# A change to a kernel

A Trainium2 kernel in raw Bass. Each change is traced through the code before it is run; then its result is given, and at the end why.

## The inputs

The reference program's inputs, by name, type and shape:

~~~text
r_dense_features: float32 [512, 128]
ids: int32 [512, 26]
tbl_0: float32 [1000, 128]
tbl_1: float32 [12500, 128]
tbl_2: float32 [1000, 128]
tbl_3: float32 [12500, 128]
tbl_4: float32 [1000, 128]
tbl_5: float32 [1250, 128]
tbl_6: float32 [12500, 128]
tbl_7: float32 [12500, 128]
tbl_8: float32 [125000, 128]
tbl_9: float32 [12500, 128]
tbl_10: float32 [12500, 128]
tbl_11: float32 [12500, 128]
tbl_12: float32 [1250, 128]
tbl_13: float32 [1000, 128]
tbl_14: float32 [1250, 128]
tbl_15: float32 [12500, 128]
tbl_16: float32 [1000, 128]
tbl_17: float32 [1000, 128]
tbl_18: float32 [12500, 128]
tbl_19: float32 [1250, 128]
tbl_20: float32 [1000, 128]
tbl_21: float32 [1000, 128]
tbl_22: float32 [1000, 128]
tbl_23: float32 [1000, 128]
tbl_24: float32 [1000, 128]
tbl_25: float32 [1000, 128]
W_top1: float32 [607, 512]
b_top1: float32 [512]
W_top2: float32 [512, 256]
b_top2: float32 [256]
W_top3: float32 [256, 1]
~~~

## The kernel

This version passes the check below.

~~~python
from contextlib import ExitStack
import concourse.bass as bass
from concourse import mybir
B = 512
D = 128
VOCAB = [1000, 12500, 1000, 12500, 1000, 1250, 12500, 12500, 125000, 12500, 12500, 12500, 1250, 1000,
         1250, 12500, 1000, 1000, 12500, 1250, 1000, 1000, 1000, 1000, 1000, 1000]
NT = len(VOCAB)
F = NT + 1
P = 128
T = B // P
QS = 32
SLOTS = P // 4
H1, H2 = 512, 256
N1, N2 = H1 // P, H2 // P
WARM = 4, 6
HOT_FROM = [0, 0, 0, 0, 0, 0, 0, 2, 2, 2]
HOT = len(HOT_FROM)
EARLY = HOT_FROM.count(0)
HOT_ROWS = min(VOCAB)
HR = 8
HP = HOT_ROWS // HR
HALVES = [slice(0, HR // 2), slice(HR // 2, HR)]
HA = HP // 16 * 16
STEPS = 3 * HR
RAWS = 3
LANDED = 32
SPREAD = [2, 4, 7, HOT]
HOT_TABLES = [i for i in range(NT) if VOCAB[i] == HOT_ROWS][:HOT]
TABLES = HOT_TABLES + [i for i in range(NT) if i not in HOT_TABLES]
FEATURES = [0] + [1 + i for i in TABLES]
FIRST_GATHERED = [sum(t >= start for start in HOT_FROM) for t in range(T)]
ROW0 = [sum(NT - FIRST_GATHERED[u] for u in range(t)) - FIRST_GATHERED[t] for t in range(T)]
ROWS = sum(NT - first for first in FIRST_GATHERED)
GROUPS = [[range(a, min(a + 4, NT)) for a in range(first, NT, 4)] for first in FIRST_GATHERED[:-1]]
HALF = SLOTS // 2
LAST = FIRST_GATHERED[-1]
DUOS = (NT - LAST) // 2
assert LAST + 2 * DUOS == NT
GROUPS.append([range(a, b) for a, b in ((0, 4), (4, DUOS), (DUOS, DUOS + 4), (DUOS + 4, 2 * DUOS - 1), (2 * DUOS - 1, 2 * DUOS))])
LAST_HALF_GROUPS = 2, 5
SHIFTS = (F - 1) // 2
ZROWS = F + SHIFTS
PAIRS = F * SHIFTS
PC = 3
KP = PAIRS // PC
PF = F // PC
GRAM_PARTS = 4
PART = SLOTS // GRAM_PARTS
WHOLE = [(0, F, 0), (F, ZROWS, 0)]
SECOND_END = 2 * PF + SHIFTS
PIECES = [(0, PF, 0), (PF + 1, F, PF + 1), (F, SECOND_END, 0), (SECOND_END, ZROWS, SECOND_END - F)]
PIECES_READ = [1, 3, 4]
KEEP_WARM = 20, 6, 2, 24
AFTER_HOT = [[], [("group", 0, 0)], [("group", 0, 1)], [("dense",)], [("group", 0, 2)], [("group", 0, 3), ("group", 0, 4)], []]
ITEMS = []
for _i in range(EARLY):
    ITEMS += [("hot", _i)] + AFTER_HOT[_i]
ITEMS += [("group", 1, 0), ("group", 1, 1), ("group", 1, 2), ("hot", 7), ("group", 1, 3), ("group", 1, 4)]
ITEMS += [("hot", 8), ("group", 2, 0), ("hot", 9)] + [("group", 2, g) for g in range(1, len(GROUPS[2]))]
ITEMS += [("group", 3, g) for g in range(len(GROUPS[3]))]
BANKS, _turned = [], 0
for _item in ITEMS:
    BANKS.append((2 + _item[1] % 2 if _item[1] <= EARLY else 2) if _item[0] == "hot" else _turned % 2)
    _turned += _item[0] != "hot"
BY_VECTOR = [("group", 3, 1), ("group", 3, 3)]
EYE, B1 = 0, P
PACKED = B1 + N1
def by_vector(item):
    return item in BY_VECTOR
def hot_columns(i):
    return slice(HOT_FROM[i] * P, B)
def copies(n, vector):
    return sum(by_vector(x) == vector for x in ITEMS[: n + 1])
def hot_done(i):
    return ITEMS.index(("hot", i)) + 1
def zs_done(t, c):
    if t < T - 1:
        return len(WHOLE) * (t + 1)
    return len(WHOLE) * t + PIECES_READ[c]
def of_last(n):
    half, duo = divmod(n, DUOS)
    return half, LAST + 2 * duo
def pair_rows():
    rows = []
    for f in range(F):
        for k in range(1, SHIFTS + 1):
            lo, hi = sorted((FEATURES[f], FEATURES[(f + k) % F]))
            rows.append(D + lo * F - lo * (lo + 1) // 2 + hi - lo - 1)
    return rows
def build(nc, dense, ids, cells, stack, hot_ids, hot_rows, tables, w1, w2, b2, w3, packed, out, ids_half):
    fp32, bf16, fp16, i32 = mybir.dt.float32, mybir.dt.bfloat16, mybir.dt.float16, mybir.dt.int32
    ALU = mybir.AluOpType
    ACT = mybir.ActivationFunctionType
    with ExitStack() as ctx:
        def sb(name, shape, dt=fp32):
            return ctx.enter_context(nc.sbuf_tensor(name, shape, dt))
        def pb(name, shape):
            return ctx.enter_context(nc.psum_tensor(name, shape, fp32))
        def sem(name):
            return ctx.enter_context(nc.semaphore(name))
        def top(x):
            return x.bitcast(bf16)[..., 1::2]
        idx = sb("idx", [P, T, NT], i32)
        cell = sb("cell", [P, 2, 2 * DUOS], i32)
        row = sb("row", [P, 2 * DUOS], i32)
        dense_rows = sb("dense_rows", [P, T, D])
        rows = sb("rows", [P, ROWS, D])
        xt = sb("xt", [D, T, P, F])
        xd = sb("xd", [D, T, P])
        small = sb("small", [P, PACKED])
        eye = small[:, EYE : EYE + P]
        b1s = small[:, B1 : B1 + N1]
        hot_row = sb("hot_row", [HP, HR])
        ids_first = sb("ids_first", [1, 2 * B], i32)
        ids16_first = sb("ids16_first", [1, 2 * B], fp16)
        ones16 = sb("ones16", [1, P], fp16)
        ids_rows = sb("ids_rows", [HOT - 2, B], i32)
        ids16 = sb("ids16", [HOT - 2, B], fp16)
        idb = sb("idb", [P, HOT, B], fp16)
        raw = [sb(f"raw{i}", [HP, HR, D]) for i in range(RAWS)]
        rest = [sb(f"rest{i}", [HP, HR, D]) for i in range(2)]
        low = [sb(f"low{i}", [HP, HR, D], bf16) for i in range(2)]
        onehot = [sb(f"onehot{i}", [HP, HR, B], bf16) for i in range(2)]
        idle = sb("idle", [P, 512], bf16)
        zs = sb("zs", [P, ZROWS * QS])
        flat = sb("flat", [P, PAIRS])
        pairs = sb("pairs", [KP, PC, P])
        w1s = sb("w1s", [P, 2 + PC, H1])
        w1d = sb("w1d", [P, H1])
        w2s = sb("w2s", [P, N1, H2])
        b2s = sb("b2s", [P, H2])
        w3s = sb("w3s", [P, H2])
        h1 = sb("h1", [P, N1, P])
        weighted = sb("weighted", [P, H2])
        ysq = sb("ysq", [P, T, QS])
        yt = sb("yt", [P, T, QS])
        p_tr = [pb(f"p_tr{i}", [P, 512]) for i in range(2)]
        p_gram = pb("p_gram", [P, SLOTS * QS])
        p_pair = pb("p_pair", [P, 512])
        p_hot = pb("p_hot", [P, 512])
        p_h1 = pb("p_h1", [P, 512])
        p_h2 = pb("p_h2", [P, 512])
        p_items = p_tr + [p_hot, p_h1]
        p_last_pairs = [p_pair, p_tr[0], p_tr[1]]
        s_ids = sem("s_ids")
        s_cell = sem("s_cell")
        s_row = sem("s_row")
        s_hot_row = sem("s_hot_row")
        s_ids_first = sem("s_ids_first")
        s_ids16_first = sem("s_ids16_first")
        s_ids_rows = sem("s_ids_rows")
        s_ids16 = sem("s_ids16")
        s_ids_half = sem("s_ids_half")
        s_idb = [sem(f"s_idb{i}") for i in range(len(SPREAD) - 1)]
        s_bcast = sem("s_bcast")
        s_idb_first = sem("s_idb_first")
        s_idb_second = sem("s_idb_second")
        s_dense = sem("s_dense")
        s_small = sem("s_small")
        s_w1d_in = sem("s_w1d_in")
        s_w1p = sem("s_w1p")
        s_w2 = sem("s_w2")
        s_w3 = sem("s_w3")
        s_b2 = sem("s_b2")
        s_bias = sem("s_bias")
        s_first_raw = [sem(f"s_first_raw{h}") for h in range(2)]
        s_raw = [sem(f"s_raw{i}") for i in range(RAWS)]
        s_rows = [[sem(f"s_rows{t}_{g}") for g in range(len(GROUPS[t]))] for t in range(T)]
        s_idle = sem("s_idle")
        s_clear = sem("s_clear")
        s_w1d = sem("s_w1d")
        s_rest = sem("s_rest")
        s_low = sem("s_low")
        s_onehot = sem("s_onehot")
        s_tr = sem("s_tr")
        s_act = sem("s_act")
        s_dve = sem("s_dve")
        s_gram = sem("s_gram")
        s_zs = sem("s_zs")
        s_flat = sem("s_flat")
        s_pt = sem("s_pt")
        s_pairs = sem("s_pairs")
        s_pairs_dve = sem("s_pairs_dve")
        s_l1 = sem("s_l1")
        s_h1 = sem("s_h1")
        s_h1_dve = sem("s_h1_dve")
        s_l2 = sem("s_l2")
        s_sum = sem("s_sum")
        s_y = sem("s_y")
        s_out = sem("s_out")
        block = ctx.enter_context(nc.Block())
        def raw_landed(i):
            return s_raw[i % RAWS], LANDED * (i // RAWS + (i % RAWS != 0))
        @block.sync
        def _(sp):
            def load_hot(i):
                table = tables[HOT_TABLES[i]].rearrange("(p k) d -> p k d", k=HR)
                for part in (slice(0, HA), slice(HA, HP)):
                    sp.dma_start(raw[i % RAWS][part, :, :], table[part, :, :]).then_inc(s_raw[i % RAWS], 16)
            def spread_ids(n):
                a, b = SPREAD[n : n + 2]
                rows_of = bass.AP(ids_half.tensor, ids_half.offset + (a - 2) * B, [[0, P], [B, b - a], [1, B]])
                sp.dma_start(idb[:, a:b, :], rows_of).then_inc(s_idb[n], 16)
            sp.dma_start(idx[:, :, :], ids.rearrange("(t p) f -> p t f", p=P)).then_inc(s_ids, 16)
            first = tables[HOT_TABLES[0]].rearrange("(p k) d -> p k d", k=HR)
            for h, half in enumerate(HALVES):
                for part in (slice(0, HA), slice(HA, HP)):
                    sp.dma_start(raw[0][part, half, :], first[part, half, :]).then_inc(s_first_raw[h], 16)
            sp.wait_ge(s_ids16, 1)
            sp.dma_start(ids_half, ids16[:, :]).then_inc(s_ids_half, 16)
            load_hot(1)
            sp.wait_ge(s_ids_half, 16)
            spread_ids(0)
            load_hot(2)
            sp.dma_start(cell[:, :, :], cells).then_inc(s_cell, 16)
            sp.dma_start(dense_rows[:, :, :], dense.rearrange("(t p) d -> p t d", p=P)).then_inc(s_dense, 16)
            spread_ids(1)
            w1_pairs = w1[2 * D :, :].rearrange("(c p) n -> p c n", p=KP)
            w2_rows = w2.rearrange("(k p) n -> p k n", p=P)
            for i in range(RAWS, HOT):
                sp.wait_ge(s_tr, hot_done(i - RAWS))
                load_hot(i)
                if i == RAWS:
                    sp.dma_start(w1s[:, 0:2, :], w1[0 : 2 * D, :].rearrange("(k p) n -> p k n", p=D)).then_inc(s_w1d_in, 16)
                    spread_ids(2)
                elif i <= RAWS + PC:
                    c = i - RAWS - 1
                    sp.dma_start(w1s[0:KP, 2 + c, :], w1_pairs[:, c, :]).then_inc(s_w1p, 16)
                elif i == RAWS + PC + 1:
                    sp.dma_start(w2s[:, :, :], w2_rows).then_inc(s_w2, 16)
            for t in range(T):
                sp.wait_ge(s_y, t + 1)
                sp.dma_start(out[t * P : (t + 1) * P, :].rearrange("(q s) o -> q (s o)", s=QS), yt[0:P:QS, t, :]).then_inc(s_out, 16)
            sp.wait_ge(s_out, 16 * T)
        @block.gpsimd
        def _(pool):
            pool.wait_ge(s_ids, 16)
            for t in range(T - 1):
                for g, group in enumerate(GROUPS[t]):
                    for j in group:
                        pool.indirect_dma_start(
                            rows[:, ROW0[t] + j, :], None, tables[TABLES[j]],
                            bass.IndirectOffsetOnAxis(ap=idx[:, t, j : j + 1], axis=0),
                        ).then_inc(s_rows[t][g], 16)
            pool.wait_ge(s_row, 1)
            for g, group in enumerate(GROUPS[T - 1]):
                for n in group:
                    pool.indirect_dma_start(
                        rows[:, ROW0[T - 1] + LAST + n, :], None, stack,
                        bass.IndirectOffsetOnAxis(ap=row[:, n : n + 1], axis=0),
                    ).then_inc(s_rows[T - 1][g], 16)
        def copy_out(copy, n):
            kind, *which = ITEMS[n]
            bank = p_items[BANKS[n]]
            if kind == "group":
                t, g = which
                if t == T - 1:
                    half, f = of_last(GROUPS[t][g][0])
                    size = 2 * len(GROUPS[t][g])
                    dst = xt[:, t, :, 1 + f : 1 + f + size].rearrange("d (q s) f -> d f q s", s=SLOTS)
                    src = bank[:, 0 : size * P // 2].rearrange("d (f q s) -> d f q s", f=size, s=HALF)
                    return copy(dst[:, :, :, half * HALF : (half + 1) * HALF], src)
                size, f = len(GROUPS[t][g]), 1 + GROUPS[t][g][0]
                dst = xt[:, t, :, f : f + size].rearrange("d b f -> d f b")
                return copy(dst, bank[:, 0 : size * P].rearrange("d (f b) -> d f b", f=size))
            f, t0 = (1 + which[0], HOT_FROM[which[0]]) if which else (0, 0)
            return copy(xt[:, t0:, :, f], bank[:, t0 * P :].rearrange("d (t b) -> d t b", b=P))
        @block.scalar
        def _(act):
            act.dma_start(ids_first[:, :], hot_ids[0:2, :].rearrange("(o a) b -> o (a b)", o=1)).then_inc(s_ids_first, 16)
            act.dma_start(hot_row[:, :], hot_rows).then_inc(s_hot_row, 16)
            act.dma_start(ids_rows[:, :], hot_ids[2:, :]).then_inc(s_ids_rows, 16)
            act.dma_start(small[:, :], packed).then_inc(s_small, 16)
            act.dma_start(b2s[:, :], b2.to_broadcast([P, H2])).then_inc(s_b2, 16)
            act.dma_start(w3s[:, :], w3.to_broadcast([P, H2])).then_inc(s_w3, 16)
            act.wait_ge(s_bcast, 2)
            nc.scalar.copy(idb[0:HP, 1, :], p_tr[1][0:HP, :]).then_inc(s_idb_second, 1)
            def copy_here(*item):
                n = ITEMS.index(item)
                act.wait_ge(s_tr, n + 1)
                if item == ("dense",):
                    nc.scalar.copy(xd[:, :, :], p_items[BANKS[n]][:, :].rearrange("d (t b) -> d t b", b=P))
                copy_out(nc.scalar.copy, n).then_inc(s_act, 1)
            def pick(t, c, end):
                z = zs[:, :]
                shift = 1 if t == T - 1 and c == 0 else QS
                z = bass.AP(z.tensor, z.offset + shift + c * PF * (QS + 1), [z.ap[0], [QS + 1, (end - c) * PF], [shift, SHIFTS]])
                act.wait_ge(s_zs, zs_done(t, end - 1))
                if t:
                    act.wait_ge(s_pt, t)
                once = flat[:, c * KP : end * KP].rearrange("p (f k) -> p f k", k=SHIFTS)
                nc.scalar.copy(once, z).then_inc(s_flat, 1)
            def pairs_out(t):
                act.wait_ge(s_pt, t + 1)
                if t:
                    act.wait_ge(s_l1, t)
                for a, b in ((0, 1), (1, PC)):
                    turned = p_pair[0:KP, a * P : b * P].rearrange("p (c b) -> p c b", b=P)
                    nc.scalar.copy(pairs[:, a:b, :], turned).then_inc(s_pairs, 1)
            def relu(t, outputs):
                act.wait_ge(s_l1, t + 1)
                if t:
                    act.wait_ge(s_l2, t)
                for n in outputs:
                    nc.scalar.activation(h1[:, n, :], p_h1[:, n * P : (n + 1) * P], ACT.Relu,
                                         bias=b1s[:, n : n + 1]).then_inc(s_h1, 1)
            for i in range(EARLY):
                copy_here("hot", i)
                for item in AFTER_HOT[i]:
                    copy_here(*item)
            act.wait_ge(s_small, 16)
            copy_here("group", 1, 0)
            copy_here("group", 1, 1)
            copy_here("group", 1, 2)
            copy_here("hot", 7)
            copy_here("group", 1, 3)
            pick(0, 0, PC)
            copy_here("group", 1, 4)
            pairs_out(0)
            copy_here("hot", 8)
            relu(0, range(N1))
            copy_here("group", 2, 0)
            pick(1, 0, PC)
            pairs_out(1)
            copy_here("hot", 9)
            copy_here("group", 2, 1)
            copy_here("group", 2, 2)
            copy_here("group", 2, 3)
            relu(1, range(N1))
            copy_here("group", 3, 0)
            pick(2, 0, PC)
            pairs_out(2)
            relu(2, range(N1))
            copy_here("group", 3, 2)
            copy_here("group", 3, 4)
            def last_pairs_out(c):
                act.wait_ge(s_pt, T + c)
                nc.scalar.copy(pairs[:, c, :], p_last_pairs[c][0:KP, 0:P]).then_inc(s_pairs, 1)
            pick(T - 1, 0, 1)
            act.wait_ge(s_l1, T - 1)
            last_pairs_out(0)
            pick(T - 1, 1, 2)
            pick(T - 1, 2, 3)
            last_pairs_out(2)
            relu(T - 1, range(N1 // 2))
        @block.vector
        def _(dve):
            nc.vector.memset(idle[:, :], 0.0).then_inc(s_idle, 1)
            nc.vector.memset(ones16[:, :], 1.0)
            dve.wait_ge(s_ids_first, 16)
            nc.vector.tensor_copy(ids16_first[:, :], ids_first[:, :]).then_inc(s_ids16_first, 1)
            dve.wait_ge(s_ids_rows, 16)
            nc.vector.tensor_copy(ids16[:, :], ids_rows[:, :]).then_inc(s_ids16, 1)
            nc.vector.memset(ysq[:, :, :], 0.0)
            dve.wait_ge(s_bcast, 1)
            nc.vector.tensor_copy(idb[0:HP, 0, :], p_tr[0][0:HP, :]).then_inc(s_idb_first, 1)
            dve.wait_ge(s_hot_row, 16)
            def compare(i):
                if i == 0:
                    dve.wait_ge(s_idb_first, 1)
                elif i == 1:
                    dve.wait_ge(s_idb_second, 1)
                else:
                    dve.wait_ge(s_idb[sum(i >= start for start in SPREAD) - 1], 16)
                if i >= 2:
                    dve.wait_ge(s_tr, hot_done(i - 2))
                cols = hot_columns(i)
                for k in range(HR):
                    nc.vector.tensor_scalar(onehot[i % 2][:, k, cols], idb[0:HP, i, cols], hot_row[:, k : k + 1], None,
                                            ALU.is_equal).then_inc(s_onehot, 1)
            def split(i):
                if i:
                    dve.wait_ge(*raw_landed(i))
                for h, half in enumerate(HALVES):
                    if i == 0:
                        dve.wait_ge(s_first_raw[h], LANDED)
                    words = raw[i % RAWS][:, half, :]
                    nc.vector.tensor_sub(rest[i % 2][:, half, :], words, top(words)).then_inc(s_rest, 1)
                for h, half in enumerate(HALVES):
                    dve.wait_ge(s_rest, 2 * i + h + 1)
                    words = rest[i % 2][:, half, :]
                    nc.vector.tensor_sub(low[i % 2][:, half, :], words, top(words)).then_inc(s_low, 1)
            def mixed(i):
                parts = raw[i % RAWS], rest[i % 2], low[i % 2]
                dve.wait_ge(s_idb[sum(i >= start for start in SPREAD) - 1], 16)
                dve.wait_ge(s_tr, hot_done(i - 2))
                cols = hot_columns(i)
                for n in range(4):
                    for k in (2 * n, 2 * n + 1):
                        nc.vector.tensor_scalar(onehot[i % 2][:, k, cols], idb[0:HP, i, cols], hot_row[:, k : k + 1], None,
                                                ALU.is_equal).then_inc(s_onehot, 1)
                    level, h = divmod(n, 2)
                    if n == 0:
                        dve.wait_ge(*raw_landed(i))
                    if level:
                        dve.wait_ge(s_rest, 2 * i + h + 1)
                    words = parts[level][:, HALVES[h], :]
                    nc.vector.tensor_sub(parts[level + 1][:, HALVES[h], :], words, top(words)).then_inc(
                        s_low if level else s_rest, 1)
            def turn_gram(t):
                z = zs[:, :].rearrange("p (g f) -> p g f", f=QS)
                gram = p_gram[:, :].rearrange("p (s g) -> p g s", g=QS)
                dve.wait_ge(s_gram, t + 1)
                if t:
                    dve.wait_ge(s_flat, t)
                for a, b, g in WHOLE if t < T - 1 else PIECES:
                    nc.vector.transpose(z[:, a:b, :], gram[:, g : g + b - a, :]).then_inc(s_zs, 1)
            def copy_here(*item):
                n = ITEMS.index(item)
                dve.wait_ge(s_tr, n + 1)
                copy_out(nc.vector.tensor_copy, n).then_inc(s_dve, 1)
            def bias(t):
                nc.vector.tensor_copy(p_h2[:, 0:H2], b2s[:, :]).then_inc(s_bias, 1)
            def results_out(t):
                if t == 0:
                    dve.wait_ge(s_w3, 16)
                dve.wait_ge(s_l2, t + 1)
                nc.vector.scalar_tensor_tensor(weighted[:, :], p_h2[:, 0:H2], 0.0, w3s[:, :], ALU.max, ALU.mult,
                                               accum_out=ysq[:, t, 0:1]).then_inc(s_sum, 1)
                dve.wait_ge(s_sum, t + 1)
                if t < T - 1:
                    bias(t + 1)
                nc.vector.transpose(yt[:, t, :], ysq[:, t, :]).then_inc(s_y, 1)
            for i in range(HOT - 1):
                if i == 4:
                    nc.vector.memset(p_gram[:, :], 0.0).then_inc(s_clear, 1)
                if i == 6:
                    dve.wait_ge(s_w1d_in, 16)
                    nc.vector.tensor_add(w1d[:, :], w1s[:, 0, :], w1s[:, 1, :]).then_inc(s_w1d, 1)
                if i < EARLY:
                    compare(i)
                    split(i)
                else:
                    mixed(i)
            dve.wait_ge(s_cell, 16)
            nc.vector.tensor_add(row[:, :], cell[:, 0, :], cell[:, 1, :]).then_inc(s_row, 1)
            dve.wait_ge(s_b2, 16)
            bias(0)
            turn_gram(0)
            mixed(9)
            turn_gram(1)
            results_out(0)
            turn_gram(2)
            results_out(1)
            copy_here("group", 3, 1)
            results_out(2)
            copy_here("group", 3, 3)
            turn_gram(3)
            dve.wait_ge(s_pt, T + 1)
            dve.wait_ge(s_l1, T - 1)
            nc.vector.tensor_copy(pairs[:, 1, :], p_last_pairs[1][0:KP, 0:P]).then_inc(s_pairs_dve, 1)
            dve.wait_ge(s_l1, T + 1)
            dve.wait_ge(s_l2, T - 1)
            for n in range(N1 // 2, N1):
                nc.vector.tensor_scalar(h1[:, n, :], p_hot[:, (n - 2) * P : (n - 1) * P], b1s[:, n : n + 1], 0.0,
                                        ALU.add, ALU.max).then_inc(s_h1_dve, 1)
            results_out(T - 1)
        @block.tensor
        def _(pe):
            order = []
            def through(last, *item):
                order.append(item)
                assert ITEMS[len(order) - 1] == item
                last.then_inc(s_tr, 1)
            def bank_free(n):
                if BANKS[n] in BANKS[:n]:
                    last = max(m for m in range(n) if BANKS[m] == BANKS[n])
                    vector = by_vector(ITEMS[last])
                    pe.wait_ge(s_dve if vector else s_act, copies(last, vector))
            def features_copied(t, groups):
                n = max(n for n, x in enumerate(ITEMS) if x[0] == "group" and x[1] == t and x[2] < groups
                        or x[0] == "hot" and HOT_FROM[x[1]] <= t)
                pe.wait_ge(s_act, copies(n, False))
                if copies(n, True):
                    pe.wait_ge(s_dve, copies(n, True))
            def select(i, a=0, b=STEPS):
                n = ITEMS.index(("hot", i))
                cols = hot_columns(i)
                if a == 0:
                    bank_free(n)
                    if i:
                        pe.wait_ge(*raw_landed(i))
                for step in range(a, b):
                    j, k = divmod(step, HR)
                    h = k // (HR // 2)
                    if j == 0 and i < EARLY:
                        pe.wait_ge(s_onehot, HR * i + k + 1)
                    elif step == 0:
                        pe.wait_ge(s_onehot, HR * (i + 1))
                    if k % (HR // 2) == 0:
                        if j == 0 and i == 0:
                            pe.wait_ge(s_first_raw[h], LANDED)
                        elif j == 1:
                            pe.wait_ge(s_rest, 2 * i + h + 1)
                        elif j == 2:
                            pe.wait_ge(s_low, 2 * i + h + 1)
                    part = top(raw[i % RAWS][:, k, :]) if j == 0 else top(rest[i % 2][:, k, :]) if j == 1 else low[i % 2][:, k, :]
                    last = nc.tensor.matmul(p_items[BANKS[n]][:, cols], part, onehot[i % 2][:, k, cols],
                                            start=step == 0, stop=step == STEPS - 1)
                if b == STEPS:
                    through(last, "hot", i)
            def turn_dense():
                n = ITEMS.index(("dense",))
                bank_free(n)
                pe.wait_ge(s_dense, 16)
                for t in range(T):
                    last = nc.tensor.transpose(p_items[BANKS[n]][:, t * P : (t + 1) * P], dense_rows[:, t, :], eye)
                through(last, "dense")
            def turn_group(t, g):
                n = ITEMS.index(("group", t, g))
                if (t, g) == (0, 0):
                    pe.wait_ge(s_idb_first, 1)
                elif (t, g) == (0, 1):
                    pe.wait_ge(s_idb_second, 1)
                bank_free(n)
                pe.wait_ge(s_rows[t][g], 16 * len(GROUPS[t][g]))
                for m, j in enumerate(GROUPS[t][g]):
                    last = nc.tensor.transpose(p_items[BANKS[n]][:, m * P : (m + 1) * P], rows[:, ROW0[t] + j + (LAST if t == T - 1 else 0), :], eye)
                through(last, "group", t, g)
            def gram(t, part):
                if t == T - 1:
                    if part % (GRAM_PARTS // 2) == 0:
                        features_copied(t, LAST_HALF_GROUPS[part // (GRAM_PARTS // 2)])
                elif part == 0:
                    features_copied(t, len(GROUPS[t]))
                if part == 0:
                    if t:
                        pe.wait_ge(s_zs, zs_done(t - 1, PC - 1))
                    else:
                        pe.wait_ge(s_clear, 1)
                for s in range(part * PART, (part + 1) * PART):
                    for q in range(4):
                        x = xt[:, t, q * SLOTS + s, :]
                        last = nc.tensor.matmul(p_gram[q * QS : q * QS + F, s * QS : s * QS + F], x, x, start=True, stop=True)
                if part == GRAM_PARTS - 1:
                    last.then_inc(s_gram, 1)
            def layer1_bank(t, n):
                if t == T - 1 and n >= N1 // 2:
                    return p_hot[:, (n - 2) * P : (n - 1) * P]
                return p_h1[:, n * P : (n + 1) * P]
            def layer1_dense(t, outputs=range(N1)):
                for n in outputs:
                    if n == 0:
                        if t:
                            pe.wait_ge(s_h1, N1 * t)
                        else:
                            pe.wait_ge(s_w1d, 1)
                            pe.wait_ge(s_act, copies(ITEMS.index(("hot", EARLY)), False))
                    nc.tensor.matmul(layer1_bank(t, n), w1d[:, n * P : (n + 1) * P], xd[:, t, :],
                                     start=n == 0 or t == T - 1 and n == N1 // 2, stop=False, skip_group_check=True)
            def turn_pairs(t, c, bank):
                pe.wait_ge(s_flat, t + (c + 1 if t == T - 1 else 1))
                return nc.tensor.transpose(bank, flat[:, c * KP : (c + 1) * KP], eye)
            def turn_all_pairs(t):
                if t:
                    pe.wait_ge(s_pairs, 2 * t)
                for c in range(PC):
                    last = turn_pairs(t, c, p_pair[0:KP, c * P : (c + 1) * P])
                last.then_inc(s_pt, 1)
            def layer1(t, n, c):
                return nc.tensor.matmul(layer1_bank(t, n), w1s[0:KP, 2 + c, n * P : (n + 1) * P], pairs[:, c, :],
                                        start=False, stop=c == PC - 1, skip_group_check=True)
            def layer1_first(t):
                if t == 0:
                    pe.wait_ge(s_w1p, 16 * PC)
                pe.wait_ge(s_pairs, 2 * t + 1)
                for n in range(N1):
                    layer1(t, n, 0)
            def layer1_others(t):
                pe.wait_ge(s_pairs, 2 * t + 2)
                for n in range(N1):
                    for c in range(1, PC):
                        last = layer1(t, n, c)
                last.then_inc(s_l1, 1)
            def layer2(t, k):
                if k == 0:
                    if t == 0:
                        pe.wait_ge(s_w2, 16)
                    pe.wait_ge(s_bias, t + 1)
                if t == T - 1 and k >= N1 // 2:
                    pe.wait_ge(s_h1_dve, k - 1)
                else:
                    pe.wait_ge(s_h1, N1 * t + k + 1)
                last = nc.tensor.matmul(p_h2[:, 0:H2], h1[:, k, :], w2s[:, k, :], start=False, stop=k == N1 - 1, skip_group_check=True)
                if k == N1 - 1:
                    last.then_inc(s_l2, 1)
            def keep_warm(bank, count, columns=512):
                for _ in range(count):
                    nc.tensor.matmul(bank[:, 0:columns], idle[:, 0:P], idle[:, 0:columns], start=True, stop=True)
            pe.wait_ge(s_idle, 1)
            keep_warm(p_h1, WARM[0])
            pe.wait_ge(s_ids16_first, 1)
            for n in range(2):
                nc.tensor.matmul(p_tr[n][0:HP, :], ones16[:, 0:HP], ids16_first[:, n * B : (n + 1) * B],
                                 start=True, stop=True).then_inc(s_bcast, 1)
            keep_warm(p_h1, WARM[1] - 1)
            keep_warm(p_h2, 1)
            for i in range(EARLY):
                select(i)
                if i == 0:
                    pe.wait_ge(s_small, 16)
                for kind, *which in AFTER_HOT[i]:
                    if kind == "dense":
                        turn_dense()
                    else:
                        turn_group(*which)
            select(7, 0, HR)
            for part in range(GRAM_PARTS):
                gram(0, part)
                select(7, HR + 4 * part, HR + 4 * part + 4)
                if part < 3:
                    turn_group(1, part)
            turn_group(1, 3)
            select(8, 0, 2 * HR)
            layer1_dense(0)
            turn_group(1, 4)
            turn_all_pairs(0)
            select(8, 2 * HR)
            layer1_first(0)
            gram(1, 0)
            layer1_others(0)
            gram(1, 1)
            select(9, 0, HR)
            layer2(0, 0)
            layer2(0, 1)
            gram(1, 2)
            turn_group(2, 0)
            gram(1, 3)
            layer2(0, 2)
            layer2(0, 3)
            layer1_dense(1)
            select(9, HR, 2 * HR)
            turn_all_pairs(1)
            select(9, 2 * HR)
            turn_group(2, 1)
            layer1_first(1)
            turn_group(2, 2)
            turn_group(2, 3)
            layer1_others(1)
            gram(2, 0)
            layer2(1, 0)
            layer2(1, 1)
            gram(2, 1)
            turn_group(3, 0)
            layer2(1, 2)
            gram(2, 2)
            layer2(1, 3)
            gram(2, 3)
            layer1_dense(2)
            turn_group(3, 1)
            keep_warm(p_hot, KEEP_WARM[0], P)
            turn_all_pairs(2)
            keep_warm(p_hot, KEEP_WARM[1], P)
            layer1_first(2)
            gram(3, 0)
            layer1_others(2)
            gram(3, 1)
            for k in range(N1):
                layer2(2, k)
            turn_group(3, 2)
            keep_warm(p_hot, KEEP_WARM[3], P)
            turn_group(3, 3)
            layer1_dense(T - 1)
            turn_group(3, 4)
            for part in range(GRAM_PARTS // 2, GRAM_PARTS):
                gram(T - 1, part)
            keep_warm(p_tr[1], KEEP_WARM[2])
            pe.wait_ge(s_pairs, 2 * (T - 1))
            turn_pairs(T - 1, 0, p_last_pairs[0][0:KP, 0:P]).then_inc(s_pt, 1)
            pe.wait_ge(s_pairs, 2 * T - 1)
            layer1(T - 1, 0, 0)
            turn_pairs(T - 1, 1, p_last_pairs[1][0:KP, 0:P]).then_inc(s_pt, 1)
            layer1(T - 1, 1, 0)
            turn_pairs(T - 1, 2, p_last_pairs[2][0:KP, 0:P]).then_inc(s_pt, 1)
            layer1(T - 1, 2, 0)
            layer1(T - 1, 3, 0)
            pe.wait_ge(s_pairs_dve, 1)
            for n in range(N1):
                layer1(T - 1, n, 1)
            pe.wait_ge(s_pairs, 2 * T)
            for n in range(N1):
                last = layer1(T - 1, n, 2)
                if n % 2:
                    last.then_inc(s_l1, 1)
            for k in range(N1):
                layer2(T - 1, k)
def kernel(**inputs):
    import numpy as np
    import concourse.bacc as bacc
    from concourse.bass_utils import run_bass_kernel_spmd as run
    nc = bacc.Bacc("TRN2", target_bir_lowering=False, num_devices=1)
    arrays = {}
    def given(name, a):
        a = np.ascontiguousarray(a)
        arrays[name] = a
        return nc.dram_tensor(name, a.shape, mybir.dt.from_np(a.dtype), kind="ExternalInput").ap()
    w1 = np.asarray(inputs["W_top1"])
    order = list(range(D)) + list(range(w1.shape[0] - D, w1.shape[0])) + pair_rows()
    ids = np.asarray(inputs["ids"])
    base = dict(zip(TABLES[LAST:], np.cumsum([0] + [VOCAB[i] for i in TABLES[LAST:]])))
    slots = np.arange(P).reshape(4, 2, HALF).transpose(1, 0, 2).reshape(2, P // 2)
    cells = np.zeros((P, 2, 2 * DUOS), np.int32)
    for n in range(2 * DUOS):
        half, j = of_last(n)
        for side in range(2):
            table = TABLES[j + side]
            cells[side * P // 2 : (side + 1) * P // 2, 0, n] = ids[(T - 1) * P + slots[half], table]
            cells[side * P // 2 : (side + 1) * P // 2, 1, n] = base[table]
    stack = given("stack", np.concatenate([np.asarray(inputs[f"tbl_{i}"]) for i in TABLES[LAST:]]))
    tables = [given(f"table{i}", inputs[f"tbl_{i}"]) for i in range(NT)]
    rows = np.arange(HOT_ROWS, dtype=np.float32).reshape(HP, HR)
    packed = np.concatenate([np.eye(P, dtype=np.float32), np.asarray(inputs["b_top1"]).reshape(N1, P).T], axis=1)
    args = [
        given("dense", inputs["r_dense_features"]),
        given("ids_", ids[:, TABLES]),
        given("cells", cells),
        stack,
        given("hot_ids", ids[:, HOT_TABLES].T),
        given("hot_rows", rows),
        tables,
        given("w1", w1[order]),
        given("w2", inputs["W_top2"]),
        given("b2", np.asarray(inputs["b_top2"]).reshape(1, H2)),
        given("w3", np.asarray(inputs["W_top3"]).reshape(1, H2)),
        given("packed", packed),
        nc.dram_tensor("out", (B, 1), mybir.dt.float32, kind="ExternalOutput").ap(),
        nc.dram_tensor("ids_half", (HOT - 2, B), mybir.dt.float16).ap(),
    ]
    build(nc, *args)
    return run(nc, [arrays], core_ids=[0]).results[0]["out"]
~~~

## The check

Each version is built for the chip and then run in the instruction-level simulator with its race detector on. The run must end, and the outputs must be finite and agree with the reference within bounds. A version can fail by a data race, a semaphore race, a deadlock, NaN or inf, wrong values, a read of memory that it has not written, or a refusal by the build. The simulator fills memory that was never written with NaN and refuses most reads of bytes that still belong to an earlier tile.

## Change 1, to the kernel above

~~~diff
--- before.py
+++ after.py
@@ -51,7 +51,7 @@
 SECOND_END = 2 * PF + SHIFTS
 PIECES = [(0, PF, 0), (PF + 1, F, PF + 1), (F, SECOND_END, 0), (SECOND_END, ZROWS, SECOND_END - F)]
 PIECES_READ = [1, 3, 4]
-KEEP_WARM = 20, 6, 2, 24
+KEEP_WARM = 20, 25
 AFTER_HOT = [[], [("group", 0, 0)], [("group", 0, 1)], [("dense",)], [("group", 0, 2)], [("group", 0, 3), ("group", 0, 4)], []]
 ITEMS = []
 for _i in range(EARLY):
@@ -386,18 +386,19 @@
                 dve.wait_ge(s_idb[sum(i >= start for start in SPREAD) - 1], 16)
                 dve.wait_ge(s_tr, hot_done(i - 2))
                 cols = hot_columns(i)
-                for n in range(4):
-                    for k in (2 * n, 2 * n + 1):
-                        nc.vector.tensor_scalar(onehot[i % 2][:, k, cols], idb[0:HP, i, cols], hot_row[:, k : k + 1], None,
-                                                ALU.is_equal).then_inc(s_onehot, 1)
-                    level, h = divmod(n, 2)
-                    if n == 0:
+                for k in range(HR):
+                    nc.vector.tensor_scalar(onehot[i % 2][:, k, cols], idb[0:HP, i, cols], hot_row[:, k : k + 1], None,
+                                            ALU.is_equal).then_inc(s_onehot, 1)
+                    level, quarter = divmod(k, 4)
+                    part = slice(2 * quarter, 2 * quarter + 2)
+                    if k == 0:
                         dve.wait_ge(*raw_landed(i))
                     if level:
-                        dve.wait_ge(s_rest, 2 * i + h + 1)
-                    words = parts[level][:, HALVES[h], :]
-                    nc.vector.tensor_sub(parts[level + 1][:, HALVES[h], :], words, top(words)).then_inc(
-                        s_low if level else s_rest, 1)
+                        dve.wait_ge(s_rest, 2 * i + quarter // 2 + 1)
+                    words = parts[level][:, part, :]
+                    last = nc.vector.tensor_sub(parts[level + 1][:, part, :], words, top(words))
+                    if quarter % 2:
+                        last.then_inc(s_low if level else s_rest, 1)
             def turn_gram(t):
                 z = zs[:, :].rearrange("p (g f) -> p g f", f=QS)
                 gram = p_gram[:, :].rearrange("p (s g) -> p g s", g=QS)
@@ -636,6 +637,8 @@
             turn_group(2, 1)
             layer1_first(1)
             turn_group(2, 2)
+            pe.wait_ge(s_act, copies(ITEMS.index(("hot", HOT - 1)), False))
+            keep_warm(p_hot, KEEP_WARM[1], P)
             turn_group(2, 3)
             layer1_others(1)
             gram(2, 0)
@@ -651,21 +654,19 @@
             turn_group(3, 1)
             keep_warm(p_hot, KEEP_WARM[0], P)
             turn_all_pairs(2)
-            keep_warm(p_hot, KEEP_WARM[1], P)
             layer1_first(2)
             gram(3, 0)
             layer1_others(2)
             gram(3, 1)
-            for k in range(N1):
+            turn_group(3, 2)
+            for k in range(N1 - 1):
                 layer2(2, k)
-            turn_group(3, 2)
-            keep_warm(p_hot, KEEP_WARM[3], P)
             turn_group(3, 3)
-            layer1_dense(T - 1)
             turn_group(3, 4)
+            layer2(2, N1 - 1)
             for part in range(GRAM_PARTS // 2, GRAM_PARTS):
                 gram(T - 1, part)
-            keep_warm(p_tr[1], KEEP_WARM[2])
+            layer1_dense(T - 1)
             pe.wait_ge(s_pairs, 2 * (T - 1))
             turn_pairs(T - 1, 0, p_last_pairs[0][0:KP, 0:P]).then_inc(s_pt, 1)
             pe.wait_ge(s_pairs, 2 * T - 1)
~~~

### Trace

1. The hunks in order.
 - `KEEP_WARM = 20, 25`: a tuple of two; indices 2 and 3 vanish.
 - `mixed(i)` (i = 7, 8, 9): the splits go from four half-size subtractions to eight of two k-columns; touches `rest`, `low`, `s_rest`, `s_low`, `s_onehot`.
 - After `turn_group(2, 2)`: a wait on `s_act`, then 25 matmuls into `p_hot[:, 0:128]`.
 - Tail: the `p_hot` warm-up after `turn_all_pairs(2)` goes; `turn_group(3, 2)` moves ahead of `layer2(2, 0..2)`; `layer2(2, 3)` moves behind `turn_group(3, 4)`; `layer1_dense(3)` moves behind `gram(3, 2..3)`; warm-ups on `p_hot` and `p_tr[1]` go.

2. Does any use still index past the tuple? The remaining uses are `KEEP_WARM[0]` after `turn_group(3, 1)` and the new `KEEP_WARM[1]`. The opening warm-up uses `WARM`. All are in range.

3. Run `mixed(7)`: `level, quarter = divmod(k, 4)`.
 - k = 0: level 0, quarter 0, columns 0:2 of `rest[1]` from `raw[1]`, after `raw_landed(7)`, no increment.
 - k = 1: columns 2:4, `s_rest` becomes 15. k = 3: columns 6:8, `s_rest` 16.
 - k = 4: level 1, waits `s_rest` >= 14 + 0 + 1 = 15, columns 0:2 of `low[1]`. k = 5: `s_low` 15.
 - k = 6: quarter 2, waits 14 + 1 + 1 = 16. k = 7: `s_low` 16.
 Two increments each per table, as before. For i = 9 the last values are 20 and 20, agreeing with `2 * i + h + 1` at h = 1.

4. Do the unsignalled even quarters escape ordering? PE reads `rest` columns 0..3 after `s_rest` >= 2i+1, raised by the subtraction on columns 2:4. The columns 0:2 subtraction precedes it on VectorE. The Trainium skill's PSUM page states that VectorE queues are strict FIFO, and engine-attached increments fire on completion. In the VectorE page's warning about reading a preceding result with no semaphore, the remedies include one intervening op or a semaphore; here k = 4 has both: it waits `s_rest` 15, and the columns 2:4 write, more compares and further subtractions lie between. The passing code relies on the same relation across engines: `ones16` is memset with no increment, and PE reads it after `s_ids16_first`, raised by a later VectorE copy. Closed by `if quarter % 2: last.then_inc(...)`, odd being the later of each pair.

5. Could `rest[i % 2]` or `low[i % 2]` be overwritten too early, or `raw` reloaded under a quarter read? The entry wait `s_tr >= hot_done(i - 2)` stays, and precedes every write. `load_hot` ends at table 9 and waits only for the selects of tables 0 to 6; no `load_hot` follows for the `raw` buffers of tables 7 to 9, the ones read in quarters. Operands: `[125, 2, 128]` fp32 and its `top` bf16 view, output fp32 or bf16; the same forms as before with 2 instead of 4 columns. `s_onehot` still rises by 8 per table, which `HR * (i + 1)` needs.

6. The new warm-up writes `p_hot`, where `BANKS` puts hot 9 (9 > EARLY = 7, so bank 2). Is its result still unread? The wait is `copies(ITEMS.index(("hot", 9)), False)`, counting all ScalarE copies through hot 9. ScalarE's issue order hot 8, (2,0), hot 9 matches ITEMS, and vector items belong only to t = 3. So the hot 9 copy has finished before the first matmul. The values go nowhere: the next users are the later warm-up, then `layer1_dense(3)` with start at n = 2.

7. Can that wait hang? ScalarE before hot 9: `pick(1)` needs `s_zs` 4 from `turn_gram(1)`, needing `s_gram` 2, issued by PE earlier. `pairs_out(1)` needs `s_pt` 2 and `s_l1` 1, both issued earlier. The hot 9 copy needs `select(9, 2 * HR)`, which is before `turn_group(2, 1)`. Its inputs come from `mixed(9)`, which VectorE runs after `turn_gram(0)`. Nothing there needs a PE instruction after the new wait.

8. Moved transposes. Non-hot items are numbered: dense and t = 0 take 0..5, t = 1 takes 6..10, t = 2 takes 11..14, t = 3 takes 15..19. So (3,0), (3,2), (3,4) use `p_tr[1]`; (3,1), (3,3) use `p_tr[0]`. `turn_group(3, 2)` waits for the copy of (3,0), already demanded by `gram(3, 0)`. `turn_group(3, 3)` waits for VectorE's copy of (3,1). `turn_group(3, 4)` waits for ScalarE's copy of (3,2). The `through` order (3,2), (3,3), (3,4) still matches ITEMS.

9. Is there a cycle through the late `layer2(2, 3)`? It raises `s_l2` to 3, which `results_out(2)` awaits, and VectorE's copy of (3,3) stands behind that. `turn_group(3, 3)` needs only `s_dve` 1, ahead of `results_out(2)`. `turn_group(3, 4)` needs ScalarE's copy of (3,2), after `relu(2)`, which wants `s_l1` 3 and `s_l2` 2; both come from earlier PE work. Then `layer2(2, 3)` needs `s_h1` 12 from `relu(2)`. Only after it does `gram(3, 2)` demand `s_dve` 2 through `features_copied(3, 5)`. The order is acyclic.

10. Does splitting the `p_h2` accumulation harm it? The matmuls between write `p_tr` banks; on trn2 a first matmul clears bits only in its own bank and quadrants, so `p_h2`'s bits stand. `bias(3)` overwrites `p_h2` only after `s_l2` 3 and the weighted read.

11. `layer1_dense(3)` later: n = 0 waits `s_h1` 12, so `relu(2)` has read `p_h1`. Starts at n = 0 (`p_h1`) and n = 2 (`p_hot`); n = 1 and n = 3 find cleared bits and overwrite. It still precedes `layer1(3, 0, 0)`. On `p_hot`, hot 9 was copied out long before.

12. Removed warm-ups carried no waits. `p_tr[0]` and `p_tr[1]` are reused for the last pair transposes after `features_copied(3, 5)` covers all copies of t = 3; `p_pair` after `s_pairs` 6. ScalarE's last `pick` needs `s_gram` 4, raised before `layer1_dense(3)`, so nothing stalls.

13. Weighing: no fault remains. The riskiest new access is the 25-matmul write into `p_hot`, closed by the `s_act` wait through hot 9; next is the unsignalled even quarter, closed by in-order VectorE and the odd quarter's increment. The forecast is that the version should pass.

Verdict before the run: it passes the check (chance of passing: 94 in 100).

### Result

The version passed the check.

## Why change 1 passed

A near version failed with a data race:

~~~text
PsumBankConflict: PSUM bank conflict (core 0): Activation READ(p_hot) and the earlier PE WRITE(p_hot) both use PSUM bank 5, partitions 0-31, and nothing orders them: the earlier instruction is PE instruction #600 and engine Activation is only synchronized with PE instructions through #584.
Prior Instruction I-1468 :  PE Matmult out=[dt.float32@p_hot_set:[[512, 128], [1, 128]]] in=[dt.bfloat16@idle_set:[[512, 128], [1, 128]], dt.bfloat16@idle_set:[[512, 128], [1, 128]]] start_tensor_calc=True stop_tensor_calc=True tile_size=(128, 128) tile_position=(0, 0) 
[cut]
~~~

From that version to this one:

~~~diff
--- before.py
+++ after.py
@@ -638,4 +638,5 @@
             layer1_first(1)
             turn_group(2, 2)
+            pe.wait_ge(s_act, copies(ITEMS.index(("hot", HOT - 1)), False))
             keep_warm(p_hot, KEEP_WARM[1], P)
             turn_group(2, 3)
~~~

The easiest place to break is the added warm-up on `p_hot`: 25 matmuls write the bank that holds table 9's selected rows. ScalarE must copy those out first with `copy_here("hot", 9)`. That copy waits on `s_tr`, which orders it after `select(9, 2 * HR)` but not before later PE writes.

The earlier PE waits do not cover it. The hot 9 copy is the one that raises `s_act` to 22. `turn_group(2, 2)` waits through `bank_free` only for the copy of group (2, 0), so `s_act` 21. `layer1_first(1)` waits for `pairs_out(1)`, which ScalarE runs before hot 9. The line `pe.wait_ge(s_act, copies(ITEMS.index(("hot", HOT - 1)), False))` demands 22.

The near version differs by that one line and failed: the message names a PE write of `p_hot` from `idle` and an Activation read of `p_hot`, with Activation ordered only behind PE through #584 and the write at #600. The printed part of the message does not show the reading instruction, but the code leaves only the hot 9 copy: ScalarE reads `p_hot` only in copies of hot tables, and `bank_free` in `select(9, 0, HR)` has already waited for the copy of hot 8. The rule is the message's; the Trainium skill's PSUM page likewise says that TensorE writing a bank and quadrant while ScalarE reads it is an error. In this version the simulator pass shows the wait suffices there; a chip run is not run.

The trace in hindsight. The forecast was right. Step 6 decided it: the wait counts every ScalarE copy through hot 9, and its value recounts to 22, with group (2, 0) at 21. Step 7 is what makes that wait safe: `select(9, 2 * HR)` and all inputs of ScalarE's earlier work are issued before it, and `pick(1)` needs `s_zs` 4, `pairs_out(1)` `s_pt` 2 and `s_l1` 1, as stated. The trace did not show that earlier PE waits stop at 21, which is why the added wait is needed. It left no open doubt.

To carry over. When filler matmuls are added to a PSUM bank whose last result another engine still copies out, check that a PE wait before them counts that very copy, since the waits of neighbouring work may stop one copy short.
